# A change to a kernel

A Trainium2 kernel in raw Bass. Each change is traced through the code before it is run; then its result is given, and at the end why.

## The inputs

The reference program's inputs, by name, type and shape:

~~~text
x: float32 [128, 32, 512]
cond_128: float32 [128, 128]
fside_S_0: float32 [32]
L0_cond_W0: float32 [128, 128]
L0_cond_b0: float32 [128]
L0_cond_W1: float32 [128, 128]
L0_cond_b1: float32 [128]
L0_cond_W2: float32 [128, 8]
L0_cond_b2: float32 [8]
L0_cond_weight: float32 [8, 32, 32, 1]
L0_cond_bias_k: float32 [8, 32]
L0_attn_Wq: float32 [512, 512]
L0_attn_Wk: float32 [512, 128]
L0_attn_Wv: float32 [512, 128]
L0_attn_Wo: float32 [512, 512]
L0_cond2_weight: float32 [32, 8, 9]
L0_cond2_c_weight: float32 [32, 128]
L0_ffn_base_W: float32 [512, 512]
L0_ffn_base_b: float32 [512]
L0_ffn_router_W: float32 [15, 512]
L0_ffn_router_b: float32 [15]
L0_ffn_A: float32 [8, 16, 512]
L0_ffn_B: float32 [8, 512, 16]
L0_ffn_expert_map: int32 [15]
~~~

## The kernel

This version passes the check below. Parts that the changes do not touch are left out, as marked.

~~~python
from contextlib import ExitStack
import numpy as np
import concourse.bass as bass
from concourse import mybir
F32 = mybir.dt.float32
F32R = mybir.dt.float32r
BF16 = mybir.dt.bfloat16
I32 = mybir.dt.int32
ALU = mybir.AluOpType
ACT = mybir.ActivationFunctionType
AX = mybir.AxisListType
P = 128
B = 128
S = 32
D = 512
NB = P // S
G = B // NB
HD = 16
HALF = HD // 2
NKV = 8
NQ = 4
KC = D // P
PH = 4
TAPS = 9
PAD = 4
SHIFTS = 3
CG = 8
NE = 8
RANK = 16
NR = 2 * NE - 1
NAR = 256
LORA_SCALE = 2.0
NCOND = 8
VW = HD + 1
MASKED = -1e30
C_ID = 0
C_CAUSAL = C_ID + P
C_KV = C_CAUSAL + S
C_SEQ = C_KV + NKV
# ... lines 40 to 59 left out
def live(u):
    return not isinstance(u, int) or 0 <= u < G
def peeled(t, n):
    return isinstance(t, int) and t == n
# ... lines 64 to 66 left out
def build(nc, x, cond, fside, cW0, cb0, cW1, cb1, cW2, cb2, cweight, cbias, Wq, Wk, Wv, Wo,
          convw, convc, baseW, baseb, routerW, routerb, loraA, loraB, emap, const, out):
    with ExitStack() as ctx:
        def sb(name, shape, dt=F32):
            return ctx.enter_context(nc.sbuf_tensor(name, shape, dt))
        def sem(name):
            return ctx.enter_context(nc.semaphore(name))
        cst = sb("cst", [P, C_N])
        ident = cst[:, C_ID:C_ID + P]
        kvmask = cst[:, C_KV:C_KV + NKV]
        seqmask = cst[:, C_SEQ:C_SEQ + NB]
        ident16 = sb("ident16", [P, P], BF16)
        causal16 = sb("causal16", [P, D], BF16)
        wqkv_hi = sb("wqkv_hi", [P, KC, D + 2 * P], F32R)
        wqkv_lo = sb("wqkv_lo", [P, KC, D + 2 * P], F32R)
        wo_hi = sb("wo_hi", [P, NQ, D], F32R)
        wo_lo = sb("wo_lo", [P, NQ, D], F32R)
        base_hi = sb("base_hi", [P, PH, D], F32R)
        base_lo = sb("base_lo", [P, PH, D], F32R)
        ar_hi = sb("ar_hi", [P, PH, NAR], F32R)
        ar_lo = sb("ar_lo", [P, PH, NAR], F32R)
        lora_hi = sb("lora_hi", [P, D], F32R)
        lora_lo = sb("lora_lo", [P, D], F32R)
        mixw = sb("mixw", [P, G, NB, S])
        mixb = sb("mixb", [P, B * S])
        convb = sb("convb", [P, B * S])
        convW = sb("convW", [P, SHIFTS, PH, S])
        basebB = sb("basebB", [P, D])
        routerbB = sb("routerbB", [P, NR])
        emapB = sb("emapB", [P, NR], I32)
# ... lines 97 to 99 left out
        rawq = raw[:, 0:2048].rearrange("p (c n) -> p c n", c=KC)
        rawkv = raw[:, 2048:3072].rearrange("p (c n) -> p c n", c=KC)
        rawA = raw[:, 3072:3584]
        rawB = raw[:, 3584:4096].rearrange("p (j e r) -> p j e r", e=NE, j=PH)
        rawR = raw[:, 4096:4608]
        sx = raw[:, 0:1024]
        pr = raw[:, 1024:2048]
        prT = raw[:, 2048:3072].rearrange("p (k n) -> p k n", k=NKV)
        raw2 = sb("raw2", [P, 4 * D])
        rawo = raw2[:, :].rearrange("p (g n) -> p g n", g=NQ)
        on = raw2[:, 0:D].rearrange("p (b n) -> p b n", b=NB)
        x1 = raw2[:, D:2 * D].rearrange("p (j n) -> p j n", j=PH)
        x1b = raw2[:, 2 * D:3 * D].rearrange("p (j n) -> p j n", j=PH)
        outS = raw2[:, 3 * D:4 * D]
# ... lines 114 to 121 stand in the diff
        t2 = sb("t2", [P, D + P])
        condT = sb("condT", [P, P])
        ccS = sb("ccS", [S, P])
        ccT = sb("ccT", [P, S])
        cW2S = sb("cW2S", [P, NCOND])
        cb0S = sb("cb0S", [P, 1])
        cb1S = sb("cb1S", [P, 1])
        cb2B = sb("cb2B", [P, NCOND])
# ... lines 130 to 140 stand in the diff
        cvS = sb("cvS", [S, CG * TAPS])
        cvT = sb("cvT", [P, TAPS, S])
        warm = sb("warm", [P, 1])
        xm = sb("xm", [P, D])
        xr = sb("xr", [P, D])
        ys = sb("ys", [P, D])
        y_hi = sb("y_hi", [P, D], F32R)
        y_lo = sb("y_lo", [P, D], F32R)
# ... lines 149 to 158 left out
        x1ph = sb("x1ph", [P, NB, P + 2])
# ... lines 160 to 170 left out
        sel = sb("sel", [P, NR])
        selE = sb("selE", [P, NE, NR])
# ... lines 173 to 176 left out
        mixb_dram = nc.dram_tensor("mixb_dram", [B, S], F32, kind="Internal").ap()
        convb_dram = nc.dram_tensor("convb_dram", [B, S], F32, kind="Internal").ap()
# ... lines 179 to 185 stand in the diff
        mixb_in2, wq_lo_pool, pads_sb, q_ps = sem("mixb_in2"), sem("wq_lo_pool"), sem("pads_sb"), sem("q_ps")
        h1_ps, h1_sb, h2_ps, h2_sb = sem("h1_ps"), sem("h1_sb"), sem("h2_ps"), sem("h2_sb")
        lg_ps, aM, aE, aZ, att_sb = sem("lg_ps"), sem("aM"), sem("aE"), sem("aZ"), sem("att_sb")
        attT_ps, attT_sb = sem("attT_ps"), sem("attT_sb")
        ctx_ps, ctx_sb, aggb_ps, aggb_sb = sem("ctx_ps"), sem("ctx_sb"), sem("aggb_ps"), sem("aggb_sb")
# ... lines 191 to 198 stand in the diff
        wqkv_hi_sb, wqkv_lo_sb, wo_hi_sb, wo_lo_sb = sem("wqkv_hi_sb"), sem("wqkv_lo_sb"), sem("wo_hi_sb"), sem("wo_lo_sb")
        emapF_sb, prep_sb = sem("emapF_sb"), sem("prep_sb")
        xm_in, xr_in, out_st = sem("xm_in"), sem("xr_in"), sem("out_st")
        ph_act, ph_dve = sem("ph_act"), sem("ph_dve")
        y_ps, ys_sb, y_hi_sb, y_lo_sb = sem("y_ps"), sem("ys_sb"), sem("y_hi_sb"), sem("y_lo_sb")
        qkv_ps, rope_t, qk_sb, vm_sb = sem("qkv_ps"), sem("rope_t"), sem("qk_sb"), sem("vm_sb")
        qT_ps, qT_sb, kT_sb = sem("qT_ps"), sem("qT_sb"), sem("kT_sb")
        s_ps, mx_sb, sx_sb, p_sb = sem("s_ps"), sem("mx_sb"), sem("sx_sb"), sem("p_sb")
# ... lines 207 to 214 left out
        x_g = x.rearrange("(g b) s d -> g (b s) d", b=NB)
        out_g = out.rearrange("(g b) s d -> g (b s) d", b=NB)
        def group(ap, u):
            return ap[bass.ds(u, 1), :, :].rearrange("a p n -> (a p) n")
# ... lines 219 to 225 left out
        def by_phase(copy, phases):
            for j in phases:
                for b in range(NB):
                    last = copy(x1ph[S * j:S * (j + 1), b, 1:P + 1], x1[S * b:S * (b + 1), j, :])
# ... lines 230 to 232 left out
        def _(sp):
            sp.dma_start(condS[:, :], cond).then_inc(ld["cond"], 16)
            sp.dma_start(cst[:, :], const).then_inc(ld["const"], 16)
            sp.dma_start(cW0S[:, :], cW0).then_inc(ld["cW0"], 16)
            sp.dma_start(cb0S[:, :], cb0.rearrange("(p a) -> p a", a=1)).then_inc(ld["cb0"], 16)
            sp.dma_start(cbiasS[:, :], cbias).then_inc(ld["cbias"], 16)
            sp.dma_start(cvS[:, :], convw.rearrange("o i k -> o (i k)")).then_inc(ld["convw"], 16)
            sp.dma_start(ccS[:, :], convc).then_inc(ld["cc"], 16)
# ... lines 241 to 276 stand in the diff
                    wait(sp, x1_sb, t - 1)
                    sp.dma_start(xr[:, :], group(x_g, t - 1)).then_inc(xr_in, 16)
# ... lines 279 to 285 stand in the diff
                steps(t)
            with sp.Fori(3, G - 2) as t:
# ... lines 288 to 292 left out
        def _(pe):
            mm = nc.tensor.matmul
            def product(dst, left, right):
                n = 0
                for c in range(len(left)):
                    (lh, ll), (rh, rl) = left[c], right[c]
                    for a, b in ((lh, rh), (lh, rl), (ll, rh)):
                        last = mm(dst, a, b, start=(n == 0), stop=(n == 3 * len(left) - 1))
                        n += 1
                return last
            pe.wait_ge(ld["const"], 16)
            pe.wait_ge(ld["cond"], 16)
            nc.tensor.transpose(ps[:, 0, 0:P], condS[:, :], ident).then_inc(cT_ps, 1)
            pe.wait_ge(cT_sb, 1)
            pe.wait_ge(ld["cW0"], 16)
            mm(ps[:, 1, 0:P], cW0S[:, :], condT[:, :], start=True, stop=True).then_inc(h1_ps, 1)
# ... lines 309 to 330 stand in the diff
                for k in range(TAPS):
                    last = nc.tensor.transpose(ps[:, 7, (TAPS - 1 - k) * S:(TAPS - k) * S],
                                               cvR[:, k, :, :].rearrange("o c i -> o (c i)"),
                                               cst[0:S, C_ID:C_ID + S])
# ... lines 335 to 354 stand in the diff
                                               rawR[0:NR, :].rearrange("o (p j) -> o j p", j=PH)[:, j, :],
                                               cst[0:NR, C_ID:C_ID + NR])
                    if j % 2:
# ... lines 358 to 366 stand in the diff
                pe.wait_ge(xm_in, 16 * (u + 1))
                wait(pe, out_sb, u - 2)
                for c in range(KC):
                    last = mm(ps[:, 6, c * P:(c + 1) * P], xm[:, c * P:(c + 1) * P],
                              mixw[:, bass.ds(u, 1), :, :].rearrange("p a b o -> p (a b o)"),
                              start=True, stop=True)
                last.then_inc(y_ps, 1)
            def qkv(t):
                pe.wait_ge(y_hi_sb, t + 1)
                pe.wait_ge(y_lo_sb, t + 1)
                wait(pe, sx_sb, 2 * t)
# ... lines 378 to 390 stand in the diff
            def project(u):
                pe.wait_ge(oT_hi_sb, u + 1)
                pe.wait_ge(oT_lo_sb, u + 1)
                o = [tuple(w[:, g, :, :].rearrange("p b q -> p (b q)") for w in (oT_hi, oT_lo)) for g in range(NQ)]
                product(ps[:, 4, :], o, [(wo_hi[:, g, :], wo_lo[:, g, :]) for g in range(NQ)]).then_inc(wo_ps, 1)
            def transpose_qk(t):
                pe.wait_ge(qk_sb, t + 1)
                for g in range(NQ):
# ... lines 399 to 403 left out
            def base(u):
# ... lines 405 to 441 left out
            def values(t):
                wait(pe, zs_sb, t)
                for k in range(NKV):
                    if k % 4 == 0:
                        pe.wait_ge(pT_sb, 2 * t + 1 + k // 4)
                    last = mm(ps[:, 4 + k // 4, (k % 4) * NB * VW:(k % 4 + 1) * NB * VW], prT[:, k, :],
# ... lines 448 to 455 left out
            def transpose_o(t):
                pe.wait_ge(on_sb, t + 1)
                wait(pe, ys_sb, t + 2 if live(t + 1) else 0)
                for b in range(NB):
                    last = nc.tensor.transpose(ps[:, 6, b * P:(b + 1) * P], on[:, b, :], ident)
                last.then_inc(oT_ps, 1)
            def steps(t):
                if live(t):
# ... lines 464 to 470 stand in the diff
                if live(t - 1):
# ... lines 472 to 487 stand in the diff
                    conv(t - 1)
# ... lines 489 to 503 stand in the diff
                    heads(t - 1)
                if live(t):
# ... lines 506 to 508 left out
        def _(act):
            act.dma_start(cW1S[:, :], cW1).then_inc(ld["cW1"], 16)
# ... lines 511 to 516 stand in the diff
            act.wait_ge(warm_sb, 1)
            nc.scalar.activation(warm[:, :], warm[:, :], ACT.Gelu)
            act.wait_ge(h1_ps, 1)
            act.wait_ge(ld["cb0"], 16)
            nc.scalar.activation(h1[:, :], ps[:, 1, 0:P], ACT.Gelu, bias=cb0S[:, :]).then_inc(h1_sb, 1)
            act.wait_ge(h2_ps, 1)
# ... lines 523 to 537 stand in the diff
                    copy(wo_hi[:, g, :].rearrange("p (j n) -> p j n", j=PH),
                         rawo[:, g, :].rearrange("p (n j) -> p j n", j=PH)).then_inc(wo_hi_sb, 1)
# ... lines 540 to 549 stand in the diff
                    act.wait_ge(pads_sb, 1)
                    copy(ar_hi[:, 2 * h:2 * h + 2, 0:P + NR],
                         ps[:, 4 + h, :].rearrange("p (c n) -> p c n", c=2)[:, :, 0:P + NR]).then_inc(ar_hi_sb, 1)
            def steps(t):
                if live(t - 1):
                    act.wait_ge(oT_ps, t)
                    copy(oT_hi[:, :, :, :], ps[:, 6, :].rearrange("p (b g q) -> p g b q", b=NB, g=NQ)).then_inc(oT_hi_sb, 1)
# ... lines 557 to 585 stand in the diff
                        copy(prT[:, 4 * h:4 * h + 4, :].rearrange("p k n -> p (k n)"), ps[:, 2 + h, :]).then_inc(pT_sb, 1)
                if live(t - 1):
                    act.wait_ge(zs_sb, t)
                    copy(z_hi[:, :, :].rearrange("p j n -> p (j n)"), zs).then_inc(z_hi_sb, 1)
# ... lines 590 to 595 stand in the diff
            iterate(act, steps)
        @block.gpsimd
        def _(pool):
# ... lines 599 to 628 stand in the diff
                    nc.gpsimd.tensor_tensor(wo_lo[:, g, :].rearrange("p (j n) -> p j n", j=PH),
                                            rawo[:, g, :].rearrange("p (n j) -> p j n", j=PH),
# ... lines 631 to 648 stand in the diff
                    wait(pool, out_sb, t - 1)
                    nc.gpsimd.tensor_tensor(x1b, x1, basebB[:, :].rearrange("p (n j) -> p j n", j=PH),
                                            ALU.add).then_inc(x1b_sb, 1)
            iterate(pool, steps)
        @block.vector
        def _(dve):
            v = nc.vector
            def minus(dst, value, hi):
                return v.tensor_tensor(dst, value, hi.bitcast(F32), ALU.subtract)
            v.memset(warm[:, :], 0.0).then_inc(warm_sb, 1)
            dve.wait_ge(cT_ps, 1)
            v.tensor_copy(condT[:, :], ps[:, 0, 0:P]).then_inc(cT_sb, 1)
            v.tensor_copy(ident16[:, :], ident)
            v.tensor_copy(causal16[:, :].rearrange("p (k m) -> p k m", m=S),
                          cst[:, C_CAUSAL:C_CAUSAL + S].unsqueeze(1).broadcast_to([P, D // S, S]))
            v.tensor_copy(vm[:, :, :, HD], seqmask.unsqueeze(1).broadcast_to([P, NKV, NB]))
            dve.wait_ge(ld["convw"], 16)
            v.tensor_copy(cvR, cvS[:, :].rearrange("o (i k) -> o k i", i=CG).unsqueeze(2).broadcast_to([S, TAPS, P // CG, CG])
                          ).then_inc(cvR_sb, 1)
            dve.wait_ge(cc_ps, 1)
            v.tensor_copy(ccT[:, :], ps[:, 3, 0:S]).then_inc(cc_sb, 1)
            dve.wait_ge(ctx_ps, 1)
            dve.wait_ge(ld["fside"], 16)
# ... lines 672 to 699 stand in the diff
                                cst[:, C_CONV:C_CONV + S].unsqueeze(1).broadcast_to([P, TAPS, S]), ALU.mult).then_inc(cv_sb, 1)
                dve.wait_ge(cv_sb, 1)
                dve.wait_ge(pads_sb, 1)
                for j in range(PH):
                    for s in range(SHIFTS):
                        at = TAPS - 1 - (PH * (s - 1) + j + PAD)
                        lo, hi = max(0, -at), min(PH, TAPS - at)
                        v.tensor_copy(convW[S * j:S * (j + 1), s, lo:hi, :], cvT[S * j:S * (j + 1), at + lo:at + hi, :])
# ... lines 708 to 714 stand in the diff
                dve.wait_ge(emapF_sb, 1)
                v.tensor_tensor(selE[:, :, :], emapF[:, :].unsqueeze(1).broadcast_to([P, NE, NR]),
                                cst[:, C_E:C_E + NE].unsqueeze(2).broadcast_to([P, NE, NR]), ALU.is_equal).then_inc(emapF_sb, 1)
                dve.wait_ge(emapF_sb, 2)
# ... lines 719 to 725 stand in the diff
                    last = minus(ar_lo[:, 2 * h:2 * h + 2, 0:P + NR],
                                 ps[:, 4 + h, :].rearrange("p (c n) -> p c n", c=2)[:, :, 0:P + NR],
                                 ar_hi[:, 2 * h:2 * h + 2, 0:P + NR])
                last.then_inc(prep_sb, 1)
                dve.wait_ge(ld["routerbB"], 16)
            def route(u):
                dve.wait_ge(ar_sb, u + 1)
                v.tensor_tensor(lg[:, :], arS[:, P:P + NR], routerbB[:, :], ALU.add).then_inc(lg_sb, 1)
# ... lines 734 to 786 left out
            def normalize(t):
                o5 = ps[:, 4:6, 0:4 * NB * VW].rearrange("p a (k b c) -> p a k b c", k=4, b=NB)
                for a in range(2):
# ... lines 790 to 792 left out
                    last = v.tensor_tensor(on.rearrange("p b (k d) -> p k b d", d=HD)[:, 4 * a:4 * a + 4, :, :],
# ... lines 794 to 796 left out
            def steps(t):
                if live(t - 1):
                    dve.wait_ge(oT_ps, t)
                    dve.wait_ge(oT_hi_sb, t)
                    minus(oT_lo[:, :, :, :], ps[:, 6, :].rearrange("p (b g q) -> p g b q", b=NB, g=NQ),
# ... lines 802 to 804 left out
                if live(t):
# ... lines 806 to 814 stand in the diff
                    wait(dve, x1b_sb, t - 1)
                    v.tensor_tensor(x1, ps[:, 4, :].rearrange("p (j n) -> p j n", j=PH),
# ... lines 817 to 825 stand in the diff
                if live(t - 2):
                    dve.wait_ge(hwT_hi_sb, t - 1)
                    minus(hwT_lo[:, :], ps[:, 7, 0:P], hwT_hi[:, :]).then_inc(hwT_lo_sb, 1)
# ... lines 829 to 836 stand in the diff
                    wait(dve, out_st, 16 * (t - 2))
                    v.tensor_tensor(outS.rearrange("p (n j) -> p j n", j=PH),
                                    ps[:, 6, :].rearrange("p (j n) -> p j n", j=PH), x1b, ALU.add).then_inc(out_sb, 1)
                if peeled(t, 1):
                    dve.wait_ge(convb_in, 16)
                if live(t - 1):
                    dve.wait_ge(z_ps, t)
                    v.tensor_tensor(zs.rearrange("p (j n) -> p j n", j=PH), ps[:, 5, :].rearrange("p (j n) -> p j n", j=PH),
# ... lines 845 to 853 stand in the diff
                    v.tensor_tensor(ys[:, :].rearrange("p (c n) -> p c n", c=KC), ps[:, 6, :].rearrange("p (c n) -> p c n", c=KC),
# ... lines 855 to 863 stand in the diff
_INS = ["x", "cond_128", "fside_S_0", "L0_cond_W0", "L0_cond_b0", "L0_cond_W1", "L0_cond_b1", "L0_cond_W2",
# ... lines 865 to 881 left out
~~~

## The check

Each version is built for the chip and then run in the instruction-level simulator with its race detector on. The run must end, and the outputs must be finite and agree with the reference within bounds. A version can fail by a data race, a semaphore race, a deadlock, NaN or inf, wrong values, a read of memory that it has not written, or a refusal by the build. The simulator fills memory that was never written with NaN and refuses most reads of bytes that still belong to an earlier tile.

## Change 1, to the kernel above

~~~diff
--- before.py
+++ after.py
@@ -114,8 +114,13 @@
         raw3 = sb("raw3", [P, 4 * D])
         rawbase = raw3[:, :].rearrange("p (j n) -> p j n", j=PH)
         zs = raw3[:, 0:D]
-        aggS = raw3[:, 0:S * S].rearrange("p (i o) -> p i o", i=S)
-        cwI = raw2[0:NCOND, 0:S * S].rearrange("k (i o) -> k i o", i=S)
+        aggS = convb[:, 0:S * S].rearrange("p (i o) -> p i o", i=S)
+        cwI = convb[0:NCOND, S * S:2 * S * S].rearrange("k (i o) -> k i o", i=S)
+        cwL = convb[:, 2 * S * S:2 * S * S + 2 * S].rearrange("p (h i) -> p h i", h=2)
+        weighed = convb[:, 3 * S * S:3 * S * S + S * NCOND].rearrange("p (k o) -> p k o", k=NCOND)
+        biasR = convb[0:NCOND, 3 * S * S + 512:3 * S * S + 512 + P]
+        ones8 = convb[0:NCOND, 3 * S * S + 768:3 * S * S + 768 + P]
+        mix0 = convb[:, 3 * S * S + 900:3 * S * S + 900 + S]
         network = sb("network", [P, D + P])
         condS, cW0S, cW1S, h1, h2 = (network[:, P * n:P * n + P] for n in range(5))
         t1 = network[:, :]
@@ -130,11 +135,12 @@
         cbiasS = sb("cbiasS", [NCOND, S])
         cwS = sb("cwS", [NCOND, S, S])
         fsideB = sb("fsideB", [P, S])
-        att = sb("att", [P, NCOND])
-        attE = sb("attE", [P, NCOND])
-        attM = sb("attM", [P, 1])
-        attZ = sb("attZ", [P, 1])
-        attR = sb("attR", [P, 1])
+        att2 = sb("att2", [P, 2, NCOND])
+        attE2 = sb("attE2", [P, 2, NCOND])
+        attM2 = sb("attM2", [P, 2])
+        attZ2 = sb("attZ2", [P, 2])
+        attR2 = sb("attR2", [P, 2])
+        att, attE, attR = att2[:, 1, :], attE2[:, 1, :], attR2[:, 1:2]
         attT = sb("attT", [NCOND, P])
         aggb = sb("aggb", [P, S])
         ctxb = sb("ctxb", [P, S])
@@ -179,7 +185,7 @@
         mixw_dram = nc.dram_tensor("mixw_dram", [B, S, S], F32, kind="Internal").ap()
         bank = [ctx.enter_context(nc.psum_tensor(f"bank{i}", [P, 512], F32)) for i in range(0)]
         ps = ctx.enter_context(nc.psum_tensor("ps", [P, 8, 512], F32))
-        names = ("const cond cc fside cW0 cW1 cW2 cb0 cb1 cb2 cbias cw wq wkv wo base A B R convw basebB "
+        names = ("const cond cc fside cW0 cW1 cW2 cb0 cb1 cb2 cbias cw cwL wq0 wq1 wq2 wq3 wkv wo base A B R convw basebB "
                  "routerbB emap").split()
         ld = {n: sem("ld_" + n) for n in names}
         cT_ps, cT_sb, cc_ps, cc_sb = sem("cT_ps"), sem("cT_sb"), sem("cc_ps"), sem("cc_sb")
@@ -191,8 +197,10 @@
         ctx_dram, aggb_dram, mixb_in, convb_in = sem("ctx_dram"), sem("aggb_dram"), sem("mixb_in"), sem("convb_in")
         cwI_sb, cvR_sb, cv_ps, cv_sb = sem("cwI_sb"), sem("cvR_sb"), sem("cv_ps"), sem("cv_sb")
         warm_sb, aggw_ps, aggw_act, aggw_dve = sem("warm_sb"), sem("aggw_ps"), sem("aggw_act"), sem("aggw_dve")
-        mixw_zero, mixw_out1, mixw_out, mixw_in1 = sem("mixw_zero"), sem("mixw_out1"), sem("mixw_out"), sem("mixw_in1")
+        mixw_zero, mixw_out1, mixw_out, mixw0_sb = sem("mixw_zero"), sem("mixw_out1"), sem("mixw_out"), sem("mixw0_sb")
         mixw_in2, mixw_in = sem("mixw_in2"), sem("mixw_in")
+        cwR_ps, attE0, weighed_sb, mix0_sb = sem("cwR_ps"), sem("attE0"), sem("weighed_sb"), sem("mix0_sb")
+        biasR_sb, ones_sb, mixb0_ps = sem("biasR_sb"), sem("ones_sb"), sem("mixb0_ps")
         baseT_ps, arT_ps, loraT_ps = sem("baseT_ps"), sem("arT_ps"), sem("loraT_ps")
         base_hi_sb, base_lo_sb = sem("base_hi_sb"), sem("base_lo_sb")
         ar_hi_sb, ar_lo_sb, lora_hi_sb, lora_lo_sb = sem("ar_hi_sb"), sem("ar_lo_sb"), sem("lora_hi_sb"), sem("lora_lo_sb")
@@ -241,36 +249,45 @@
             sp.dma_start(fsideB[:, :], fside.partition_broadcast(P)).then_inc(ld["fside"], 16)
             sp.wait_ge(ld["cW1"], 16)
             sp.wait_ge(ld["cb1"], 16)
-            sp.dma_start(rawq, Wq.rearrange("(c p) n -> p c n", p=P)).then_inc(ld["wq"], 16)
+            sp.dma_start(xm[:, :], group(x_g, 0)).then_inc(xm_in, 16)
+            for c in range(KC):
+                sp.dma_start(rawq[:, c, :], Wq[c * P:(c + 1) * P, :]).then_inc(ld[f"wq{c}"], 16)
             sp.dma_start(rawkv[:, :, 0:P], Wk.rearrange("(c p) n -> p c n", p=P)).then_inc(ld["wkv"], 16)
             sp.dma_start(rawkv[:, :, P:2 * P], Wv.rearrange("(c p) n -> p c n", p=P)).then_inc(ld["wkv"], 16)
-            sp.dma_start(xm[:, :], group(x_g, 0)).then_inc(xm_in, 16)
+            for j in range(PH):
+                sp.dma_start(rawB[:, j, :, :], loraB.rearrange("e (p j) r -> j p e r", j=PH)[j]).then_inc(ld["B"], 16)
+            sp.dma_start(rawA, loraA.rearrange("e r l -> (e r) l")).then_inc(ld["A"], 16)
+            sp.dma_start(rawR[0:NR, :], routerW).then_inc(ld["R"], 16)
             sp.wait_ge(aggb_sb, 1)
             sp.dma_start(mixb_dram, aggb[:, :]).then_inc(aggb_dram, 16)
-            sp.wait_ge(mixw_zero, 1)
-            sp.wait_ge(aggw_act, 1)
-            sp.wait_ge(aggw_dve, 1)
-            for b in range(NB):
-                sp.dma_start(mixw[S * b:S * (b + 1), 0, b, :], aggS[b:b + 1, :, :]
-                             ).then_inc(mixw_in1, 16)
+            for k in range(NKV):
+                sp.dma_start(rawo[HD * k:HD * (k + 1), :, :],
+                             Wo.rearrange("(k g d) n -> k d g n", k=NKV, g=NQ)[k]).then_inc(ld["wo"], 16)
             def load_mixw(lo, hi, done):
                 for b in range(NB):
                     sp.dma_start(mixw[S * b:S * (b + 1), lo:hi, b, :],
                                  mixw_dram.rearrange("(g b) i o -> b i g o", b=NB)[b, :, lo:hi, :]).then_inc(done, 16)
             mixb_row = mixb_dram.rearrange("b s -> (b s)")
+            sp.wait_ge(y_ps, 1)
+            sp.dma_start(xm[:, :], group(x_g, 1)).then_inc(xm_in, 16)
+            sp.wait_ge(mixw_zero, 1)
+            sp.wait_ge(aggw_act, 1)
+            sp.wait_ge(aggw_dve, 1)
+            sp.dma_start(mixw_dram[NB:4 * NB, :, :], aggS[NB:4 * NB, :, :]).then_inc(mixw_out1, 16)
             sp.wait_ge(aggb_dram, 16)
-            sp.dma_start(mixb[:, 0:P], mixb_row[0:P].partition_broadcast(P)).then_inc(mixb_in, 16)
-            sp.dma_start(mixw_dram[NB:4 * NB, :, :], aggS[NB:4 * NB, :, :]).then_inc(mixw_out1, 16)
-            sp.dma_start(mixw_dram[4 * NB:B, :, :], aggS[4 * NB:B, :, :]).then_inc(mixw_out, 16)
+            sp.dma_start(mixb[:, P:4 * P], mixb_row[P:4 * P].partition_broadcast(P)).then_inc(mixb_in, 16)
             sp.wait_ge(mixw_out1, 16)
             load_mixw(1, 4, mixw_in2)
-            sp.wait_ge(mixw_out, 16)
+            sp.dma_start(rawbase, baseW.rearrange("(p j) l -> p j l", j=PH)).then_inc(ld["base"], 16)
+            sp.dma_start(mixw_dram[4 * NB:B, :, :], aggS[4 * NB:B, :, :]).then_inc(mixw_out, 16)
             sp.wait_ge(ctx_sb, 1)
             sp.dma_start(convb_dram, ctxb[:, :]).then_inc(ctx_dram, 16)
-            sp.dma_start(rawbase, baseW.rearrange("(p j) l -> p j l", j=PH)).then_inc(ld["base"], 16)
+            sp.wait_ge(mixw_out, 16)
             load_mixw(4, G, mixw_in)
-            sp.dma_start(mixb[:, P:], mixb_row[P:].partition_broadcast(P)).then_inc(mixb_in2, 16)
+            sp.dma_start(mixb[:, 4 * P:], mixb_row[4 * P:].partition_broadcast(P)).then_inc(mixb_in2, 16)
             sp.wait_ge(ctx_dram, 16)
+            sp.wait_ge(mixw0_sb, 1)
+            sp.wait_ge(mixb0_ps, 1)
             sp.dma_start(convb[:, :], convb_dram.rearrange("b s -> (b s)").partition_broadcast(P)).then_inc(convb_in, 16)
             def steps(t):
                 if live(t - 1):
@@ -279,7 +296,7 @@
                 if live(t - 2):
                     wait(sp, out_sb, t - 1)
                     sp.dma_start(group(out_g, t - 2), outS).then_inc(out_st, 16)
-                if live(t + 1) and live(t + 2):
+                if live(t + 1) and live(t + 2) and not peeled(t, -1):
                     wait(sp, y_ps, t + 2)
                     sp.dma_start(xm[:, :], group(x_g, t + 2)).then_inc(xm_in, 16)
             for t in range(-1, 3):
@@ -309,22 +326,32 @@
             pe.wait_ge(ld["cW1"], 16)
             pe.wait_ge(h1_sb, 1)
             mm(ps[:, 1, 0:P], cW1S[:, :], h1[:, :], start=True, stop=True).then_inc(h2_ps, 1)
+            pe.wait_ge(ld["cwL"], 16)
+            for h in range(2):
+                last = mm(ps[:, 6, h * P:(h + 1) * P], cwL[:, h, :].unsqueeze(1).broadcast_to([P, NB, S]), ident,
+                          start=True, stop=True)
+            last.then_inc(cwR_ps, 1)
             pe.wait_ge(ld["cW2"], 16)
             pe.wait_ge(h2_sb, 1)
-            mm(ps[:, 1, 0:NCOND], h2[:, :], cW2S[:, :], start=True, stop=True).then_inc(lg_ps, 1)
+            mm(ps[:, 1, 0:NCOND], h2[:, 0:NB].unsqueeze(2).broadcast_to([P, NB, S]), cW2S[:, :], start=True, stop=True)
+            mm(ps[:, 1, NCOND:2 * NCOND], h2[:, :], cW2S[:, :], start=True, stop=True).then_inc(lg_ps, 1)
             pe.wait_ge(ld["cc"], 16)
             nc.tensor.transpose(ps[:, 3, 0:S], ccS[:, :], cst[0:S, C_ID:C_ID + S]).then_inc(cc_ps, 1)
             pe.wait_ge(cc_sb, 1)
             mm(ps[:, 7, 0:S], condT[:, :], ccT[:, :], start=True, stop=True).then_inc(ctx_ps, 1)
             pe.wait_ge(att_sb, 1)
-            nc.tensor.transpose(ps[0:NCOND, 0, 0:P], att[:, :], ident).then_inc(attT_ps, 1)
+            nc.tensor.transpose(ps[0:NCOND, 0, 0:P], att, ident).then_inc(attT_ps, 1)
             pe.wait_ge(attT_sb, 1)
             pe.wait_ge(ld["cbias"], 16)
             mm(ps[:, 2, 0:S], attT[:, :], cbiasS[:, :], start=True, stop=True).then_inc(aggb_ps, 1)
-            pe.wait_ge(cwI_sb, 1)
-            for h in range(2):
-                mm(ps[:, 4 + h, :], attT[:, :], cwI[:, S // 2 * h:S // 2 * (h + 1), :].rearrange("k i o -> k (i o)"),
-                   start=True, stop=True).then_inc(aggw_ps, 1)
+            pe.wait_ge(biasR_sb, 1)
+            pe.wait_ge(ones_sb, 1)
+            mm(ps[:, 3, 0:P], ones8, biasR, start=True, stop=True).then_inc(mixb0_ps, 1)
+            def mixing_weights():
+                pe.wait_ge(cwI_sb, 1)
+                for h in range(2):
+                    mm(ps[:, 4 + h, :], attT[:, :], cwI[:, S // 2 * h:S // 2 * (h + 1), :].rearrange("k i o -> k (i o)"),
+                       start=True, stop=True).then_inc(aggw_ps, 1)
             def prepare_conv():
                 pe.wait_ge(cvR_sb, 1)
                 pe.wait_ge(ctx_sb, 1)
@@ -335,20 +362,21 @@
                 last.then_inc(cv_ps, 1)
             def prepare_base(phases):
                 pe.wait_ge(ld["base"], 16)
+                pe.wait_ge(cv_sb, 1)
                 for j in phases:
                     if j >= 2:
                         pe.wait_ge(base_lo_sb, j - 1)
                     for jo in range(PH):
-                        last = nc.tensor.transpose(ps[:, 4 + j % 2, jo * P:(jo + 1) * P],
+                        last = nc.tensor.transpose(ps[:, 6 + j % 2, jo * P:(jo + 1) * P],
                                                    rawbase[:, jo, :].rearrange("o (p j) -> o j p", j=PH)[:, j, :],
                                                    ident)
                     last.then_inc(baseT_ps, 1)
             def prepare_ar():
                 pe.wait_ge(ld["A"], 16)
                 pe.wait_ge(ld["R"], 16)
+                pe.wait_ge(aggw_act, 1)
+                pe.wait_ge(aggw_dve, 1)
                 for j in range(PH):
-                    if j % 2 == 0:
-                        pe.wait_ge(base_lo_sb, 3 + j // 2)
                     at = ps[:, 4 + j // 2, :].rearrange("p (c n) -> p c n", c=2)[:, j % 2, :]
                     nc.tensor.transpose(at[:, 0:P], rawA.rearrange("o (p j) -> o j p", j=PH)[:, j, :], ident)
                     last = nc.tensor.transpose(at[:, P:P + NR],
@@ -358,9 +386,8 @@
                         last.then_inc(arT_ps, 1)
             def prepare_lora():
                 pe.wait_ge(ld["B"], 16 * PH)
-                pe.wait_ge(cv_sb, 1)
                 for j in range(PH):
-                    last = nc.tensor.transpose(ps[:, 7, j * P:(j + 1) * P],
+                    last = nc.tensor.transpose(ps[:, 6, j * P:(j + 1) * P],
                                                rawB[:, j, :, :].rearrange("p e r -> p (e r)"), ident)
                 last.then_inc(loraT_ps, 1)
             def mix(u):
@@ -378,13 +405,13 @@
                 y = [(y_hi[:, c * P:(c + 1) * P], y_lo[:, c * P:(c + 1) * P]) for c in range(KC)]
                 if peeled(t, 0):
                     pe.wait_ge(wqkv_hi_sb, KC)
-                    pe.wait_ge(wqkv_lo_sb, KC // 2)
-                    pe.wait_ge(wq_lo_pool, KC // 2)
+                    pe.wait_ge(wqkv_lo_sb, 2)
+                    pe.wait_ge(wq_lo_pool, 2)
                 product(ps[:, 0, :], y, [(wqkv_hi[:, c, 0:D], wqkv_lo[:, c, 0:D]) for c in range(KC)]
                         ).then_inc(q_ps, 1)
                 if peeled(t, 0):
                     pe.wait_ge(wqkv_hi_sb, KC + 1)
-                    pe.wait_ge(wqkv_lo_sb, KC // 2 + 1)
+                    pe.wait_ge(wq_lo_pool, 3)
                 product(ps[:, 1, 0:2 * P], y,
                         [(wqkv_hi[:, c, D:D + 2 * P], wqkv_lo[:, c, D:D + 2 * P]) for c in range(KC)]
                         ).then_inc(qkv_ps, 1)
@@ -464,7 +491,8 @@
                     qkv(t)
                 if peeled(t, 0):
                     prepare_conv()
-                    prepare_base((0, 1))
+                    prepare_lora()
+                    prepare_ar()
                 if peeled(t, 1):
                     pe.wait_ge(wo_hi_sb, NQ)
                     pe.wait_ge(wo_lo_sb, NQ)
@@ -472,16 +500,16 @@
                     project(t - 1)
                 if live(t):
                     transpose_qk(t)
-                if peeled(t, 0):
-                    prepare_base((2, 3))
-                    prepare_lora()
+                if peeled(t, 1):
+                    pe.wait_ge(prep_sb, 2)
+                    prepare_base((0, 1))
                 if live(t - 2):
                     base(t - 2)
                     transpose_hw(t - 2)
                 if live(t):
                     scores(t)
-                if peeled(t, 0):
-                    prepare_ar()
+                if peeled(t, 1):
+                    prepare_base((2, 3))
                 if live(t - 2):
                     lora(t - 2)
                 if live(t - 1):
@@ -489,15 +517,18 @@
                 if live(t):
                     transpose_p(t)
                 if peeled(t, -1):
-                    pe.wait_ge(mixw_in1, 16 * NB)
+                    pe.wait_ge(mixw0_sb, 1)
                 if peeled(t, 0):
                     pe.wait_ge(mixw_in2, 16 * NB)
+                    pe.wait_ge(prep_sb, 2)
+                if peeled(t, 1):
+                    pe.wait_ge(base_lo_sb, PH)
                 if peeled(t, 2):
                     pe.wait_ge(mixw_in, 16 * NB)
                 if live(t + 1):
                     mix(t + 1)
-                if peeled(t, 0):
-                    pe.wait_ge(prep_sb, 1)
+                if peeled(t, -1):
+                    mixing_weights()
                 if live(t):
                     values(t)
                 if live(t - 1):
@@ -511,6 +542,7 @@
             act.dma_start(cb1S[:, :], cb1.rearrange("(p a) -> p a", a=1)).then_inc(ld["cb1"], 16)
             act.dma_start(cW2S[:, :], cW2).then_inc(ld["cW2"], 16)
             act.dma_start(cb2B[:, :], cb2.partition_broadcast(P)).then_inc(ld["cb2"], 16)
+            act.dma_start(cwL, cweight.rearrange("(h k) o i a -> (k o) h (i a)", h=2)).then_inc(ld["cwL"], 16)
             act.dma_start(cwS[:, :, :], cweight.rearrange("k o i a -> k o (i a)")).then_inc(ld["cw"], 16)
             def copy(dst, src):
                 return nc.scalar.activation(dst, src, ACT.Copy)
@@ -523,15 +555,19 @@
             act.wait_ge(ld["cb1"], 16)
             nc.scalar.activation(h2[:, :], ps[:, 1, 0:P], ACT.Gelu, bias=cb1S[:, :]).then_inc(h2_sb, 1)
             act.wait_ge(aM, 1)
-            nc.scalar.activation(attE[:, :], att[:, :], ACT.Exp, bias=attM[:, :], accum_out=attZ[:, :]).then_inc(aE, 1)
-            act.wait_ge(aggw_ps, 1)
-            copy(aggS[:, 0:S // 2, :].rearrange("p i o -> p (i o)"), ps[:, 4, :]).then_inc(aggw_act, 1)
-            act.wait_ge(ld["wq"], 16)
+            nc.scalar.activation(attE2[:, 0, :], att2[:, 0, :], ACT.Exp, bias=attM2[:, 0:1], accum_out=attZ2[:, 0:1]
+                                 ).then_inc(attE0, 1)
+            nc.scalar.activation(attE, att, ACT.Exp, bias=attM2[:, 1:2], accum_out=attZ2[:, 1:2]).then_inc(aE, 1)
             for c in range(KC):
+                act.wait_ge(ld[f"wq{c}"], 16)
                 copy(wqkv_hi[:, c, 0:D].rearrange("p (g k d) -> p g k d", g=NQ, k=NKV),
                      rawq[:, c, :].rearrange("p (k g d) -> p g k d", k=NKV, g=NQ)).then_inc(wqkv_hi_sb, 1)
-            act.wait_ge(ld["wkv"], 32)
-            copy(wqkv_hi[:, :, D:D + 2 * P], rawkv).then_inc(wqkv_hi_sb, 1)
+            def prepare_kv():
+                act.wait_ge(ld["wkv"], 32)
+                copy(wqkv_hi[:, :, D:D + 2 * P], rawkv).then_inc(wqkv_hi_sb, 1)
+            def keep_mixing_weights():
+                act.wait_ge(aggw_ps, 1)
+                copy(aggS[:, 0:S // 2, :].rearrange("p i o -> p (i o)"), ps[:, 4, :]).then_inc(aggw_act, 1)
             def prepare_wo():
                 act.wait_ge(ld["wo"], 16 * NKV)
                 for g in range(NQ):
@@ -540,10 +576,10 @@
             def prepare_base(phases):
                 for j in phases:
                     act.wait_ge(baseT_ps, j + 1)
-                    copy(base_hi[:, j, :], ps[:, 4 + j % 2, :]).then_inc(base_hi_sb, 1)
+                    copy(base_hi[:, j, :], ps[:, 6 + j % 2, :]).then_inc(base_hi_sb, 1)
             def prepare_lora():
                 act.wait_ge(loraT_ps, 1)
-                copy(lora_hi[:, :], ps[:, 7, :]).then_inc(lora_hi_sb, 1)
+                copy(lora_hi[:, :], ps[:, 6, :]).then_inc(lora_hi_sb, 1)
             def prepare_ar():
                 for h in range(2):
                     act.wait_ge(arT_ps, h + 1)
@@ -557,29 +593,28 @@
                 if live(t - 2):
                     act.wait_ge(lgs_sb, t - 1)
                     nc.scalar.activation(ex[:, :], lgs[:, :], ACT.Exp).then_inc(ex_sb, 1)
-                if peeled(t, 0):
-                    prepare_wo()
-                    prepare_base((0, 1))
                 if live(t):
                     act.wait_ge(qT_ps, t + 1)
                     copy(qT, ps[:, 2, :].rearrange("p (g b q) -> p b g q", g=NQ, b=NB)).then_inc(qT_sb, 1)
+                if peeled(t, 0):
+                    prepare_lora()
+                    prepare_ar()
+                if peeled(t, 1):
+                    prepare_base((0, 1))
                 if live(t - 1):
                     act.wait_ge(x1_sb, t)
                     by_phase(copy, (1, 3)).then_inc(ph_act, 1)
                 if live(t - 2):
                     act.wait_ge(hwT_ps, t - 1)
                     copy(hwT_hi[:, :], ps[:, 7, 0:P]).then_inc(hwT_hi_sb, 1)
-                if peeled(t, 0):
+                if peeled(t, 1):
                     prepare_base((2, 3))
-                    prepare_lora()
                 if live(t):
                     for h in range(2):
                         act.wait_ge(sx_sb, 2 * t + 1 + h)
                         nc.scalar.activation(pr.rearrange("p (k b m) -> p b k m", k=NKV, b=NB)[:, 2 * h:2 * h + 2, :, :],
                                              sx.rearrange("p (b k m) -> p b k m", b=NB, k=NKV)[:, 2 * h:2 * h + 2, :, :],
                                              ACT.Exp, scale=HD ** -0.5).then_inc(p_sb, 1)
-                if peeled(t, 0):
-                    prepare_ar()
                 if live(t):
                     for h in range(2):
                         act.wait_ge(pT_ps, 2 * t + 1 + h)
@@ -590,6 +625,11 @@
                 if live(t + 1):
                     act.wait_ge(ys_sb, t + 2)
                     copy(y_hi[:, :], ys[:, :]).then_inc(y_hi_sb, 1)
+                if peeled(t, -1):
+                    prepare_kv()
+                    keep_mixing_weights()
+                if peeled(t, 0):
+                    prepare_wo()
                 if live(t - 1):
                     act.wait_ge(ar_ps, t)
                     copy(arS[:, :], ps[:, 7, 0:NAR]).then_inc(ar_sb, 1)
@@ -599,30 +639,25 @@
             nc.gpsimd.memset(mixw[:, :, :, :], 0.0).then_inc(mixw_zero, 1)
             pool.wait_ge(ld["cw"], 16)
             nc.gpsimd.tensor_copy(cwI, cwS[:, :, :].rearrange("k o i -> k i o")).then_inc(cwI_sb, 1)
-            nc.gpsimd.memset(x1ph[:, :, :], 0.0)
-            nc.gpsimd.memset(ar_hi[:, :, P + NR:NAR].bitcast(F32), 0.0)
-            nc.gpsimd.memset(ar_lo[:, :, P + NR:NAR].bitcast(F32), 0.0)
-            nc.gpsimd.memset(convW[:, :, :, :], 0.0).then_inc(pads_sb, 1)
-            pool.wait_ge(ld["wq"], 16)
-            pool.wait_ge(ld["wkv"], 32)
-            pool.wait_ge(aggw_ps, 2)
-            for c in range(KC // 2, KC):
+            nc.gpsimd.memset(ones8, 1.0).then_inc(ones_sb, 1)
+            pool.dma_start(emapB[:, :], emap.partition_broadcast(P)).then_inc(ld["emap"], 16)
+            pool.dma_start(routerbB[:, :], routerb.partition_broadcast(P)).then_inc(ld["routerbB"], 16)
+            pool.dma_start(basebB[:, :], baseb.partition_broadcast(P)).then_inc(ld["basebB"], 16)
+            for c in (1, 3):
+                pool.wait_ge(ld[f"wq{c}"], 16)
                 pool.wait_ge(wqkv_hi_sb, c + 1)
                 nc.gpsimd.tensor_tensor(wqkv_lo[:, c, 0:D].rearrange("p (g k d) -> p g k d", g=NQ, k=NKV),
                                         rawq[:, c, :].rearrange("p (k g d) -> p g k d", k=NKV, g=NQ),
                                         wqkv_hi[:, c, 0:D].rearrange("p (g k d) -> p g k d", g=NQ, k=NKV).bitcast(F32),
                                         ALU.subtract).then_inc(wq_lo_pool, 1)
-            pool.wait_ge(mixw_in1, 16 * NB)
-            for k in range(NKV):
-                pool.dma_start(rawo[HD * k:HD * (k + 1), :, :],
-                               Wo.rearrange("(k g d) n -> k d g n", k=NKV, g=NQ)[k]).then_inc(ld["wo"], 16)
-            pool.dma_start(rawA, loraA.rearrange("e r l -> (e r) l")).then_inc(ld["A"], 16)
-            pool.dma_start(rawR[0:NR, :], routerW).then_inc(ld["R"], 16)
-            for j in range(PH):
-                pool.dma_start(rawB[:, j, :, :], loraB.rearrange("e (p j) r -> j p e r", j=PH)[j]).then_inc(ld["B"], 16)
-            pool.dma_start(emapB[:, :], emap.partition_broadcast(P)).then_inc(ld["emap"], 16)
-            pool.dma_start(routerbB[:, :], routerb.partition_broadcast(P)).then_inc(ld["routerbB"], 16)
-            pool.dma_start(basebB[:, :], baseb.partition_broadcast(P)).then_inc(ld["basebB"], 16)
+            pool.wait_ge(ld["wkv"], 32)
+            pool.wait_ge(wqkv_hi_sb, KC + 1)
+            nc.gpsimd.tensor_tensor(wqkv_lo[:, :, D:D + 2 * P], rawkv, wqkv_hi[:, :, D:D + 2 * P].bitcast(F32),
+                                    ALU.subtract).then_inc(wq_lo_pool, 1)
+            nc.gpsimd.memset(x1ph[:, :, :], 0.0)
+            nc.gpsimd.memset(ar_hi[:, :, P + NR:NAR].bitcast(F32), 0.0)
+            nc.gpsimd.memset(ar_lo[:, :, P + NR:NAR].bitcast(F32), 0.0)
+            nc.gpsimd.memset(convW[:, :, :, :], 0.0).then_inc(pads_sb, 1)
             def prepare_wo():
                 for g in range(NQ):
                     pool.wait_ge(wo_hi_sb, g + 1)
@@ -631,18 +666,18 @@
                                             wo_hi[:, g, :].rearrange("p (j n) -> p j n", j=PH).bitcast(F32),
                                             ALU.subtract).then_inc(wo_lo_sb, 1)
             def steps(t):
-                if peeled(t, 0):
-                    prepare_wo()
                 if live(t - 1):
                     pool.wait_ge(zs_sb, t)
                     pool.wait_ge(z_hi_sb, t)
                     nc.gpsimd.tensor_tensor(z_lo[:, :, :].rearrange("p j n -> p (j n)"), zs,
                                             z_hi[:, :, :].rearrange("p j n -> p (j n)").bitcast(F32),
                                             ALU.subtract).then_inc(z_lo_sb, 1)
-                if live(t + 1):
+                if live(t + 1) and not peeled(t, -1):
                     pool.wait_ge(y_hi_sb, t + 2)
                     nc.gpsimd.tensor_tensor(y_lo[:, :], ys[:, :], y_hi[:, :].bitcast(F32),
                                             ALU.subtract).then_inc(y_lo_sb, 1)
+                if peeled(t, 0):
+                    prepare_wo()
                 if live(t - 1):
                     pool.wait_ge(x1_sb, t)
                     pool.wait_ge(ld["basebB"], 16)
@@ -672,28 +707,46 @@
             v.tensor_tensor(ctxb[:, :], ps[:, 7, 0:S], fsideB[:, :], ALU.add).then_inc(ctx_sb, 1)
             dve.wait_ge(lg_ps, 1)
             dve.wait_ge(ld["cb2"], 16)
-            v.tensor_tensor(att[:, :], ps[:, 1, 0:NCOND], cb2B[:, :], ALU.add).then_inc(aZ, 1)
+            v.tensor_tensor(att2[:, :, :], ps[:, 1, 0:2 * NCOND].rearrange("p (a k) -> p a k", a=2),
+                            cb2B[:, :].unsqueeze(1).broadcast_to([P, 2, NCOND]), ALU.add).then_inc(aZ, 1)
             dve.wait_ge(aZ, 1)
-            v.tensor_reduce(attM[:, :], att[:, :], AX.X, ALU.max, negate=True).then_inc(aM, 1)
+            v.tensor_reduce(attM2[:, :], att2[:, :, :], AX.X, ALU.max, negate=True).then_inc(aM, 1)
+            dve.wait_ge(attE0, 1)
+            dve.wait_ge(cwR_ps, 1)
+            v.tensor_tensor(weighed, ps[:, 6, 0:S * NCOND].rearrange("p (k o) -> p k o", k=NCOND),
+                            attE2[:, 0, :].unsqueeze(2).broadcast_to([P, NCOND, S]), ALU.mult).then_inc(weighed_sb, 1)
+            v.reciprocal(attR2[:, 0:1], attZ2[:, 0:1])
             dve.wait_ge(aE, 1)
-            v.reciprocal(attR[:, :], attZ[:, :]).then_inc(aZ, 1)
+            v.reciprocal(attR, attZ2[:, 1:2]).then_inc(aZ, 1)
+            dve.wait_ge(weighed_sb, 1)
+            v.tensor_reduce(mix0, weighed.rearrange("p k o -> p o k"), AX.X, ALU.add).then_inc(mix0_sb, 1)
             dve.wait_ge(aZ, 2)
-            v.tensor_scalar(att[:, :], attE[:, :], attR[:, :], None, ALU.mult).then_inc(att_sb, 1)
+            v.tensor_scalar(att, attE, attR, None, ALU.mult).then_inc(att_sb, 1)
+            dve.wait_ge(mix0_sb, 1)
+            dve.wait_ge(mixw_zero, 1)
+            v.scalar_tensor_tensor(mixw[:, 0, :, :], mix0.unsqueeze(1).broadcast_to([P, NB, S]), attR2[:, 0:1],
+                                   seqmask.unsqueeze(2).broadcast_to([P, NB, S]), ALU.mult, ALU.mult).then_inc(mixw0_sb, 1)
             dve.wait_ge(attT_ps, 1)
             v.tensor_copy(attT[:, :], ps[0:NCOND, 0, 0:P]).then_inc(attT_sb, 1)
+            dve.wait_ge(attT_sb, 1)
+            v.tensor_tensor(biasR.rearrange("k (b o) -> k b o", b=NB), attT[:, 0:NB].unsqueeze(2).broadcast_to([NCOND, NB, S]),
+                            cbiasS[:, :].unsqueeze(1).broadcast_to([NCOND, NB, S]), ALU.mult).then_inc(biasR_sb, 1)
             dve.wait_ge(aggb_ps, 1)
             v.tensor_copy(aggb[:, :], ps[:, 2, 0:S]).then_inc(aggb_sb, 1)
-            dve.wait_ge(aggw_ps, 2)
-            v.tensor_copy(aggS[:, S // 2:S, :].rearrange("p i o -> p (i o)"), ps[:, 5, :]).then_inc(aggw_dve, 1)
-            def prepare_qkv():
-                for c in range(KC // 2):
-                    dve.wait_ge(wqkv_hi_sb, c + 1)
-                    minus(wqkv_lo[:, c, 0:D].rearrange("p (g k d) -> p g k d", g=NQ, k=NKV),
-                          rawq[:, c, :].rearrange("p (k g d) -> p g k d", k=NKV, g=NQ),
-                          wqkv_hi[:, c, 0:D].rearrange("p (g k d) -> p g k d", g=NQ, k=NKV)).then_inc(wqkv_lo_sb, 1)
-            def prepare_kv():
-                dve.wait_ge(wqkv_hi_sb, KC + 1)
-                minus(wqkv_lo[:, :, D:D + 2 * P], rawkv, wqkv_hi[:, :, D:D + 2 * P]).then_inc(wqkv_lo_sb, 1)
+            dve.wait_ge(mixb0_ps, 1)
+            v.tensor_copy(mixb[:, 0:P], ps[:, 3, 0:P])
+            def prepare_q(c):
+                dve.wait_ge(ld[f"wq{c}"], 16)
+                dve.wait_ge(wqkv_hi_sb, c + 1)
+                minus(wqkv_lo[:, c, 0:D].rearrange("p (g k d) -> p g k d", g=NQ, k=NKV),
+                      rawq[:, c, :].rearrange("p (k g d) -> p g k d", k=NKV, g=NQ),
+                      wqkv_hi[:, c, 0:D].rearrange("p (g k d) -> p g k d", g=NQ, k=NKV)).then_inc(wqkv_lo_sb, 1)
+            def first_y_lo():
+                dve.wait_ge(y_hi_sb, 1)
+                minus(y_lo[:, :], ys[:, :], y_hi[:, :]).then_inc(y_lo_sb, 1)
+            def keep_mixing_weights():
+                dve.wait_ge(aggw_ps, 2)
+                v.tensor_copy(aggS[:, S // 2:S, :].rearrange("p i o -> p (i o)"), ps[:, 5, :]).then_inc(aggw_dve, 1)
             def prepare_conv():
                 dve.wait_ge(cv_ps, 1)
                 v.tensor_tensor(cvT[:, :, :], ps[:, 7, 0:TAPS * S].rearrange("p (k o) -> p k o", k=TAPS),
@@ -708,7 +761,7 @@
             def prepare_base(phases):
                 for j in phases:
                     dve.wait_ge(base_hi_sb, j + 1)
-                    minus(base_lo[:, j, :], ps[:, 4 + j % 2, :], base_hi[:, j, :]).then_inc(base_lo_sb, 1)
+                    minus(base_lo[:, j, :], ps[:, 6 + j % 2, :], base_hi[:, j, :]).then_inc(base_lo_sb, 1)
             def prepare_experts():
                 dve.wait_ge(ld["emap"], 16)
                 v.tensor_copy(emapF[:, :], emapB[:, :]).then_inc(emapF_sb, 1)
@@ -719,7 +772,7 @@
                 v.tensor_scalar(expert[:, :, :], selE[:, :, :], LORA_SCALE, None, ALU.mult).then_inc(emapF_sb, 1)
             def prepare_lora():
                 dve.wait_ge(lora_hi_sb, 1)
-                minus(lora_lo[:, :], ps[:, 7, :], lora_hi[:, :])
+                minus(lora_lo[:, :], ps[:, 6, :], lora_hi[:, :]).then_inc(prep_sb, 1)
             def prepare_ar():
                 for h in range(2):
                     dve.wait_ge(ar_hi_sb, h + 1)
@@ -806,9 +859,6 @@
                     rope(t)
                 if live(t - 2):
                     route2(t - 2)
-                if peeled(t, 0):
-                    prepare_conv()
-                    prepare_base((0, 1))
                 if live(t - 1):
                     dve.wait_ge(wo_ps, t)
                     dve.wait_ge(xr_in, 16 * t)
@@ -817,9 +867,8 @@
                                     xr[:, :].rearrange("p (n j) -> p j n", j=PH), ALU.add).then_inc(x1_sb, 1)
                 if live(t):
                     keys(t)
-                if peeled(t, 0):
-                    prepare_base((2, 3))
-                    prepare_lora()
+                if peeled(t, 1):
+                    prepare_base((0, 1))
                 if live(t - 1):
                     dve.wait_ge(x1_sb, t)
                     by_phase(v.tensor_copy, (0, 2)).then_inc(ph_dve, 1)
@@ -829,8 +878,12 @@
                 if live(t):
                     softmax(t)
                 if peeled(t, 0):
+                    prepare_lora()
                     prepare_ar()
+                    prepare_conv()
                     prepare_experts()
+                if peeled(t, 1):
+                    prepare_base((2, 3))
                 if live(t - 2):
                     dve.wait_ge(ffn_ps, t - 1)
                     dve.wait_ge(x1b_sb, t - 1)
@@ -845,9 +898,10 @@
                                     convb[:, bass.ds((t - 1) * P, P)].unsqueeze(1).broadcast_to([P, PH, P]),
                                     ALU.add).then_inc(zs_sb, 1)
                 if peeled(t, -1):
-                    prepare_qkv()
+                    prepare_q(0)
+                if peeled(t, 0):
                     dve.wait_ge(mixb_in, 16)
-                if peeled(t, 0):
+                if peeled(t, 2):
                     dve.wait_ge(mixb_in2, 16)
                 if live(t + 1):
                     dve.wait_ge(y_ps, t + 2)
@@ -855,9 +909,11 @@
                                     mixb[:, bass.ds((t + 1) * P, P)].unsqueeze(1).broadcast_to([P, KC, P]),
                                     ALU.add).then_inc(ys_sb, 1)
                 if peeled(t, -1):
-                    prepare_kv()
+                    prepare_q(2)
+                    first_y_lo()
+                    keep_mixing_weights()
                 if peeled(t, 0):
-                    dve.wait_ge(wo_lo_sb, NQ)
+                    dve.wait_ge(wo_lo_sb, 1)
                 if live(t):
                     normalize(t)
             iterate(dve, steps)
~~~

### Trace

1. The hunks in order.
- Aliases: `aggS`, `cwI` move into `convb`; new `cwL`, `weighed`, `biasR`, `ones8`, `mix0` there.
- `att*` become pairs `att2`, `attE2`, `attM2`, `attZ2`, `attR2`.
- Semaphores: `wq0..3`, `cwL`, `mixw0_sb`, `cwR_ps`, `attE0`, `weighed_sb`, `mix0_sb`, `biasR_sb`, `ones_sb`, `mixb0_ps`.
- SP: loads reordered, `mixw_in1` copies removed, `convb` load gets two new waits.
- PE: `cwR` into bank 6, doubled logits in bank 1, `mixb0` in bank 3, `mixing_weights` moved, base to banks 6/7, lora to bank 6, base to t=1.
- ACT: two Exps, per-chunk `wq` waits, moved preparations.
- Pool: `ones8`, chunks 1 and 3, kv low part, `wo` later.
- DVE: weighted sum for `mixw[:, 0]`, `biasR`, `mixb[:, 0:P]` from PSUM, `first_y_lo`, moved preparations.

2. Do the aliases in `convb` overlap? In columns: `aggS` 0:1024, `cwI` 1024:2048, `cwL` 2048:2112, `weighed` 3072:3328, `biasR` 3584:3712, `ones8` 3840:3968, `mix0` 3972:4004. The width is B*S = 4096. They are disjoint.

3. May the final `convb` load overwrite a live alias? `aggS` is read by the `mixw_out1` and `mixw_out` DMAs, both waited for. `cwI` is read before `aggw_ps`, covered by `aggw_act` and `aggw_dve`. `cwL` feeds `cwR_ps`, then `weighed`, `mix0` and `mixw0_sb`. `biasR` and `ones8` end at `mixb0_ps`. The waits on `mixw0_sb` and `mixb0_ps` close it.

4. Is the direct group-0 weight right? `cwL` has partition (k o), columns h, i. The product with `ident` gives ps[(b i), h*128 + k*32 + o], which is weight 4h+k at (o, i), matching `"p (k o) -> p k o"` with k=8. `h2[:, 0:NB]` repeated S times gives logits of batch b on rows 32b..32b+31. Multiplying by `attR2[:, 0:1]` and `seqmask` yields the block-diagonal `mixw[:, 0]`. `mixw_zero` is waited for before that write. The values match the old copies.

5. Is a three-dimensional zero-step `lhsT` legal? The printed weights elsewhere are two-dimensional. It has 128 columns and dim 0 is the partition step, the form an operand's start address and step/count pairs can carry. The Trainium skill does not say that a repeated stationary column is refused; this stays a small build risk.

6. Bank 1: the two logit matmuls each have start=True and disjoint columns 0:8 and 8:16. A second start clears bits, not data, as the Trainium skill's PSUM page states, and neither accumulates further. `h2_sb` orders the earlier ACT read.

7. Bank 6: `cwR` is read by DVE before `mixw0_sb`; `mix(0)` waits on `mixw0_sb`. Lora at t=0 follows `qkv(0)`, which waited on `y_hi_sb`, so `ys` had read the bank. `mix(1)` waits `prep_sb` ≥ 2, where lora gives 1 and ar gives 2. Base at t=1 follows `project(0)`, which waited on both oT parts, and `prep_sb` 2. `mix(2)` waits `base_lo_sb` 4. Ordered throughout.

8. `raw` and `raw2`: `wq_lo_pool` reaches 3 (chunks 1, 3, kv) and `wqkv_lo_sb` reaches 2 (chunks 0, 2). `qkv(0)` waits for those before `sx` can be written. `on` covers raw2 0:512, the g=0 slice, and `wo_lo_sb` ≥ 1 covers it. `x1` follows `wo_ps`, behind `wo_lo_sb` 4.

9. Deadlock? At t=-1 PE does `mix(0)` then `mixing_weights`; ACT and DVE both make the y parts before waiting on `aggw_ps`. SP waits `y_ps` 1 before `aggw_*`. At t=0 PE's `prepare_ar` needs `aggw_*`, already past. At t=1 PE order is base(0,1), scores, base(2,3); ACT takes (0,1) before and (2,3) before the Exps, DVE takes (2,3) after softmax. No cycle shows.

10. Who writes the bytes that `biasR` reads? DVE runs `dve.wait_ge(attT_sb, 1)`, then a `tensor_tensor` of `attT[:, 0:NB]` and `cbiasS[:, :]`. `attT` is DVE's own and waited for. `cbiasS` is written by `sp.dma_start(cbiasS[:, :], cbias).then_inc(ld["cbias"], 16)`. DVE's waits up to there are `cT_ps`, `ld["convw"]`, `cc_ps`, `ctx_ps`, `ld["fside"]`, `lg_ps`, `ld["cb2"]`, `attE0`, `cwR_ps`, `mixw_zero`, `attT_ps` and its own counters. None is `ld["cbias"]`.

11. Does a transitive path exist? The only printed wait on `ld["cbias"]` is PE's, after its wait on `attT_sb` and before the `aggb_ps` matmul. `attT_ps` is raised by a transpose issued before that wait, and DVE waits on `aggb_ps` only after the `biasR` instruction. SP, ACT and Pool print no wait on it. So no semaphore chain joins the load to the new read.

12. Could `ld["convw"]`, a later DMA on the same queue, stand in? The Trainium skill's DMA page says completion is not FIFO per issuing engine, though the semaphore write follows earlier writes of its own SDMA engine. `cbiasS` has 8 rows (k = 8) and `cvS` 32 rows (k = 16), so on silicon the later count may happen to cover it. That is timing of engine choice, not a wait on the load's own completion; a detector following semaphores has no edge. The old code had only PE read `cbiasS`, behind its wait.

13. A second place: `v.tensor_copy(mixb[:, 0:P], ps[:, 3, 0:P])` carries no increment. At t=-1 DVE reads `mixb` for `ys` after `y_ps` ≥ 1. PE's `mix(0)` depends on `mixw0_sb`, raised before the copy, so that wait does not cover it. The old `mixb_in` wait moved to t=0. The Trainium skill's Vector page says issue order does not make a same-engine read-after-write safe; `prepare_q(0)` intervenes, which removed the measured staleness, but no semaphore orders the pair.

14. Weighing: arithmetic, bank reuse and progress close. Two new DVE reads lack an ordering semaphore. `cbiasS` comes first in program order, and an unordered write/read pair there is reportable even when the data happens to be in time. Remaining doubt is whether the detector credits queue order. The forecast is a data race on `cbiasS`, with `mixb[:, 0:P]` behind it.

Verdict before the run: it fails with a data race (chance of passing: 21 in 100).

### Result

The version was refused by the build.

~~~text
AssertionError: matmul: the stationary operand (lhsT) lowers to [[4096, 128], [0, 4], [1, 32]], which must be a [K, M] pattern with exactly one free dimension (got 3 dims including the partition dim); slice or rearrange lhsT so its free dims merge (the compiler back end: "RHS AP can only have one free dimension")
  line 935, in kernel: build(nc, *args, out)
  line 309, in build: @block.tensor
  line 331, in _: last = mm(ps[:, 6, h * P:(h + 1) * P], cwL[:, h, :].unsqueeze(1).broadcast_to([P, NB, S]), ident,
~~~

## Trying a fix

Step 5 left this as a small risk, but the build refuses it. In the message, [4096, 128] is the partition dim, [0, 4] the batch repeat from `unsqueeze(1)`, and [1, 32] the row of `cwL`. Repeating 32 columns with step 0 cannot merge into one free dim of 128. The first logit matmul has the same slip: `h2[:, 0:NB].unsqueeze(2)` gives counts 4 and 32. Both repeats must exist in SBUF. `cwL` grows to 2*P columns and is loaded NB times; a second Gelu writes `h2R` beside it. Columns 2048:2304 and 2304:2432 of `convb` are free, and the final load still follows `mixw0_sb`. Steps 10 and 13 found two unordered DVE reads, of `cbiasS` and `mixb[:, 0:P]`; those receive their missing waits too.

~~~diff
--- before.py
+++ after.py
@@ -117,5 +117,6 @@
         aggS = convb[:, 0:S * S].rearrange("p (i o) -> p i o", i=S)
         cwI = convb[0:NCOND, S * S:2 * S * S].rearrange("k (i o) -> k i o", i=S)
-        cwL = convb[:, 2 * S * S:2 * S * S + 2 * S].rearrange("p (h i) -> p h i", h=2)
+        cwL = convb[:, 2 * S * S:2 * S * S + 2 * P].rearrange("p (h n) -> p h n", h=2)
+        h2R = convb[:, 2 * S * S + 2 * P:2 * S * S + 3 * P]
         weighed = convb[:, 3 * S * S:3 * S * S + S * NCOND].rearrange("p (k o) -> p k o", k=NCOND)
         biasR = convb[0:NCOND, 3 * S * S + 512:3 * S * S + 512 + P]
@@ -327,12 +328,12 @@
             pe.wait_ge(h1_sb, 1)
             mm(ps[:, 1, 0:P], cW1S[:, :], h1[:, :], start=True, stop=True).then_inc(h2_ps, 1)
-            pe.wait_ge(ld["cwL"], 16)
+            pe.wait_ge(ld["cwL"], 16 * NB)
             for h in range(2):
-                last = mm(ps[:, 6, h * P:(h + 1) * P], cwL[:, h, :].unsqueeze(1).broadcast_to([P, NB, S]), ident,
+                last = mm(ps[:, 6, h * P:(h + 1) * P], cwL[:, h, :], ident,
                           start=True, stop=True)
             last.then_inc(cwR_ps, 1)
             pe.wait_ge(ld["cW2"], 16)
             pe.wait_ge(h2_sb, 1)
-            mm(ps[:, 1, 0:NCOND], h2[:, 0:NB].unsqueeze(2).broadcast_to([P, NB, S]), cW2S[:, :], start=True, stop=True)
+            mm(ps[:, 1, 0:NCOND], h2R, cW2S[:, :], start=True, stop=True)
             mm(ps[:, 1, NCOND:2 * NCOND], h2[:, :], cW2S[:, :], start=True, stop=True).then_inc(lg_ps, 1)
             pe.wait_ge(ld["cc"], 16)
@@ -543,5 +544,7 @@
             act.dma_start(cW2S[:, :], cW2).then_inc(ld["cW2"], 16)
             act.dma_start(cb2B[:, :], cb2.partition_broadcast(P)).then_inc(ld["cb2"], 16)
-            act.dma_start(cwL, cweight.rearrange("(h k) o i a -> (k o) h (i a)", h=2)).then_inc(ld["cwL"], 16)
+            for b in range(NB):
+                act.dma_start(cwL[:, :, S * b:S * (b + 1)],
+                              cweight.rearrange("(h k) o i a -> (k o) h (i a)", h=2)).then_inc(ld["cwL"], 16)
             act.dma_start(cwS[:, :, :], cweight.rearrange("k o i a -> k o (i a)")).then_inc(ld["cw"], 16)
             def copy(dst, src):
@@ -554,4 +557,6 @@
             act.wait_ge(h2_ps, 1)
             act.wait_ge(ld["cb1"], 16)
+            nc.scalar.activation(h2R.rearrange("p (b i) -> p b i", b=NB),
+                                 ps[:, 1, 0:NB].unsqueeze(2).broadcast_to([P, NB, S]), ACT.Gelu, bias=cb1S[:, :])
             nc.scalar.activation(h2[:, :], ps[:, 1, 0:P], ACT.Gelu, bias=cb1S[:, :]).then_inc(h2_sb, 1)
             act.wait_ge(aM, 1)
@@ -729,4 +734,5 @@
             dve.wait_ge(attT_ps, 1)
             v.tensor_copy(attT[:, :], ps[0:NCOND, 0, 0:P]).then_inc(attT_sb, 1)
+            dve.wait_ge(ld["cbias"], 16)
             dve.wait_ge(attT_sb, 1)
             v.tensor_tensor(biasR.rearrange("k (b o) -> k b o", b=NB), attT[:, 0:NB].unsqueeze(2).broadcast_to([NCOND, NB, S]),
@@ -735,5 +741,5 @@
             v.tensor_copy(aggb[:, :], ps[:, 2, 0:S]).then_inc(aggb_sb, 1)
             dve.wait_ge(mixb0_ps, 1)
-            v.tensor_copy(mixb[:, 0:P], ps[:, 3, 0:P])
+            v.tensor_copy(mixb[:, 0:P], ps[:, 3, 0:P]).then_inc(biasR_sb, 1)
             def prepare_q(c):
                 dve.wait_ge(ld[f"wq{c}"], 16)
@@ -900,4 +906,5 @@
                 if peeled(t, -1):
                     prepare_q(0)
+                    dve.wait_ge(biasR_sb, 2)
                 if peeled(t, 0):
                     dve.wait_ge(mixb_in, 16)
~~~

Both stationary operands become 128 contiguous columns, so the refusal should go. The `cwL` count becomes 64 after four loads into disjoint columns, and `h2_sb` follows both Gelus in queue order. The second increment of `biasR_sb` follows PE's wait for the first, so it cannot race. The moved preparations close on a recount of their waits. What remains is a build rule on a new broadcast operand, or an ordering in a left-out line; a pass is likelier than not. Chance of passing: 70 in 100.

The patched version passed the check.

The run confirms that both stationary operands now pass the build and that the patched version passes the check; it was not run on a chip. The patch cures the refusal and gives up the unmaterialized repeat: three more `cwL` loads and one more Gelu. "Two unordered DVE reads" is false for `cbiasS`: `ld["convw"]` already orders it, so the `cbias` wait is extra order. "Both repeats must exist in SBUF" is too strict: the message also offers slicing `lhsT`, which no run tried.

## Why change 1 failed

The message supplies the deciding rule: a stationary operand has exactly one free dim after merging. No single step repeats 32 columns four times. Before the change, the group-0 weights came by copies out of `aggS`, and the logit matmul passed plain `h2[:, :]`, so no printed operand here repeated a column. The second operand, `h2[:, 0:NB]` repeated, would likely be refused next; no run reached it unmended.

On a chip. The build refuses this version, so no program exists and nothing reaches a chip.

The trace in hindsight. Step 5 met the right line and closed it wrongly. It held that a zero-step `lhsT` was "the form an operand's start address and step/count pairs can carry", and took the general operand encoding for the stationary operand's own rule. It did not count the dims left after merging, and left the refusal as "a small build risk". Its own remark that the other printed weights are two-dimensional was the clue: `project` flattens `oT_hi` with `"p b q -> p (b q)"`. Steps 4 and 6 accepted the `h2` operand without that count.

Steps 10 to 12 and 14 put `cbiasS` first, but the build stopped the version before any race could be looked for. Step 12's own figures, k = 8 inside k = 16 on one queue, with a strongly ordered increment, give an order under the Trainium skill's DMA page: each engine that carries `cbiasS` raises `ld["convw"]` only after that data. Step 10's list of waits also leaves out `dve.wait_ge(aE, 1)`, which does not bear on `cbiasS`. Step 11's "no semaphore chain joins the load to the new read" is false for the same reason, and so is step 12's "a detector following semaphores has no edge". So "may happen to cover it" was too weak, and step 14's "Two new DVE reads lack an ordering semaphore" counts one too many.

Step 13's point about `mixb[:, 0:P]` holds by the rule for a same-engine read after a write. The patched version supplies that wait, and no run shows whether the check would have reported the pair.

To carry over. When a change hands a broadcast or rearranged view to a matmul as `lhsT`, write out its step and count pairs and confirm that the free dims merge into one. A zero step beside a unit step, both with counts above 1, does not merge, so write the repetition to memory first or slice the operand over several matmuls.
